# A change to a kernel

A Trainium2 kernel in raw Bass. Each change is traced through the code before it is run; then its result is given, and at the end why.

## The inputs

From the reference program:

~~~python
kernel_name = 'mk_flamingo_gated_d1_seqx_r8_e5e71d'
~~~

The reference program's inputs, by name, type and shape:

~~~text
x: float32 [32, 128, 128]
ctx_2048: float32 [32, 128, 256]
mask_BxS2_fk1: float32 [32, 128]
g_xattn: float32 [1]
g_ffn: float32 [1]
L0_xattn_W_src: float32 [256, 256]
L0_xattn_b_src: float32 [256]
L0_xattn_W_tgt: float32 [128, 128]
L0_xattn_b_tgt: float32 [128]
L0_xattn_W_out: float32 [128, 256]
L0_xattn_b_out: float32 [128]
L0_ffn_router_w: float32 [8, 128]
L0_ffn_w1: float32 [8, 128, 512]
L0_ffn_w2: float32 [8, 512, 128]
~~~

## The kernel

This version passes the check below. Parts that the changes do not touch are left out, as marked.

~~~python
from contextlib import ExitStack
import concourse.bass as bass
from concourse import mybir
F32 = mybir.dt.float32
BF16 = mybir.dt.bfloat16
U32 = mybir.dt.uint32
I32 = mybir.dt.int32
F32R = mybir.dt.float32r
ALU = mybir.AluOpType
ACT = mybir.ActivationFunctionType
AX = mybir.AxisListType
BATCH = 32
T = 128
D = 128
SRC = 256
FCH = SRC // 128
HEADS = 8
HD = D // HEADS
HALF = HEADS // 2
VPAD = 32
EXPERTS = 8
HID = 512
HCH = HID // 128
GROUP = 4
GROUPS = BATCH // GROUP
EPS = 1e-5
SCALE = float(HD) ** -0.5
MASKED = 1e30
LAG_PROJ = 4
LAG_SCORE = 6
LAG_PV = 7
LAG_O = 8
LAG_OUT = 3
LAG_ROUTE = 4
LAG_SEND = 5
STEADY = LAG_SEND
DRAINED = GROUPS + LAG_SEND
ROW = D + 2
# ... lines 39 to 41 left out
RING = 8
XRING = 4
LAG_UP = 2
LAG_HT = 3
LAG_DOWN = 4
SLOTS = -(-(PICKS // 128 + EXPERTS - 1) // RING) * RING
SPARE = SLOTS - PICKS // 128
NOWHERE = 1 << 20
W1_STEPS = range(2 * GROUP, 2 * GROUP + EXPERTS)
# ... lines 51 to 60 left out
def sequence(g, k, lag):
    n = GROUP * g + (k - lag)
    if isinstance(n, int) and not 0 <= n < BATCH:
        return None
    return n
def group(g, lag):
    n = g - lag
    if isinstance(n, int) and not 0 <= n < GROUPS:
        return None
    return n
def outbox(G):
    shared = GROUPS - LAG_ROUTE
    if not isinstance(G, int) or G <= shared:
        return 0, G
    i = (G - shared) % 2
    return i, (G - shared - i) // 2 + (shared if i == 0 else 0)
# ... lines 77 to 89 left out
def wait(eng, sem, value):
    if not isinstance(value, int) or value > 0:
        eng.wait_ge(sem, value)
def gated_cross_attention_moe(nc, x, ctxT, mask, weights, vectors, w1, w2, ident_c, tables_c,
                              integers_c, rows, picked, out):
    with ExitStack() as stack:
# ... lines 96 to 101 left out
        ident = sb("ident", [128, 128])
        tables = sb("tables", [128, HEADS + SLOTS + EXPERTS + 128 + EXPERTS * EXPERTS])
        headmask = tables[:, 0:HEADS]
# ... lines 105 to 111 left out
        strict_b = sb("strict_b", [128, 128], BF16)
        ones_b = sb("ones_b", [128, 128], BF16)
# ... lines 114 to 116 left out
        wsrc = wts[:, 0:FCH * SRC].rearrange("p (c o) -> p c o", c=FCH)
        wtgt = wts[:, FCH * SRC:FCH * SRC + D]
        wout = wts[:, FCH * SRC + D:FCH * SRC + 3 * D]
        router = wts[:, FCH * SRC + 3 * D:FCH * SRC + 3 * D + 128]
        bkey = wts[:, FCH * SRC + 3 * D + 128:FCH * SRC + 3 * D + 129]
# ... lines 122 to 126 left out
        wout_g = sb("wout_g", [128, 2, D])
        bout_g = sb("bout_g", [128, D])
        tgates = sb("tgates", [128, 2])
        w1s = sb("w1s", [128, EXPERTS, HID])
# ... lines 131 to 139 left out
        ctxs = sb("ctxs", [128, GROUP, FCH, T])
        xn = sb("xn", [128, GROUP, D])
        xnT = sb("xnT", [128, 2, T])
        kT = sb("kT", [128, 2, T])
        qT = sb("qT", [128, 2, T])
        kblk = sb("kblk", [128, 2, HEADS, T])
        vals = sb("vals", [128, 4, HEADS, VPAD])
        prob = sb("prob", [128, 2, HEADS, T])
        probT = sb("probT", [128, 2, HEADS, T])
        rowmax = sb("rowmax", [128, 2, HEADS])
        oT = sb("oT", [128, 2, T])
        rsum = sb("rsum", [128, 2, HEADS])
        on = sb("on", [128, GROUP, D])
        onT = sb("onT", [128, GROUP, T])
# ... lines 154 to 163 left out
        rs2 = sb("rs2", [128, GROUP])
        mr2 = sb("mr2", [128, GROUP])
        x2n = sb("x2n", [128, GROUP, D])
# ... lines 167 to 180 left out
        sel_b = sb("sel_b", [128, GROUP, EXPERTS], BF16)
        before = sb("before", [128, EXPERTS], BF16)
        picks = sb("picks", [128, EXPERTS])
# ... lines 184 to 187 left out
        xr = sb("xr", [128, 2, 2, GROUP, ROW])
# ... lines 189 to 202 left out
        w1h = sb("w1h", [128, EXPERTS, HID], F32R)
# ... lines 204 to 213 left out
        ps_score = [bank("ps_score0"), bank("ps_score1")]
        ps_pT = [bank("ps_pT0"), bank("ps_pT1")]
        ps_xT = bank("ps_xT")
        ps_proj = bank("ps_proj")
        ps_o = bank("ps_o")
        ps_tail = bank("ps_tail")
# ... lines 220 to 227 left out
        s_ffnw = sem("s_ffnw")
        s_x = sem("s_x")
        s_ctx = [sem(f"s_ctx{i}") for i in range(GROUP)]
# ... lines 231 to 233 left out
        s_setup = sem("s_setup")
        s_pad0 = sem("s_pad0")
        s_pen = sem("s_pen")
        s_late = sem("s_late")
# ... lines 238 to 245 left out
        s_xnT = sem("s_xnT")
        s_proj = sem("s_proj")
        s_k = sem("s_k")
        s_q = sem("s_q")
        s_v = sem("s_v")
        s_xo = sem("s_xo")
        s_kb = sem("s_kb")
        s_sc = sem("s_sc")
        s_max = sem("s_max")
        s_cen = sem("s_cen")
        s_exp = sem("s_exp")
        s_pT = sem("s_pT")
        s_pTs = sem("s_pTs")
        s_pv = sem("s_pv")
        s_oT = sem("s_oT")
        s_o = sem("s_o")
        s_rsum = sem("s_rsum")
        s_on = sem("s_on")
        s_onTp = sem("s_onTp")
        s_onT = sem("s_onT")
        s_oproj = sem("s_oproj")
# ... lines 267 to 271 left out
        s_mr2 = sem("s_mr2")
        s_x2n = sem("s_x2n")
        s_x2Tp = sem("s_x2Tp")
        s_x2nT = sem("s_x2nT")
        s_xr = sem("s_xr")
        s_lg = sem("s_lg")
        s_rt = sem("s_rt")
        s_lexp = sem("s_lexp")
        s_rank = sem("s_rank")
        s_pos = sem("s_pos")
        s_send = [sem(f"s_send{i}") for i in range(2)]
# ... lines 283 to 285 left out
        s_w1h = sem("s_w1h")
# ... lines 287 to 299 left out
        s_yb = [sem(f"s_yb{i}") for i in range(GROUPS)]
# ... lines 301 to 303 left out
        ROUTE = 23
        SELECTED = 18
        STATS = 2 * GROUP
        POS = 5
        SEND = 16 * 2 * GROUP
# ... lines 309 to 315 left out
        def flat(ap):
            return ap.rearrange("p a b -> p (a b)")
        def heads(ap):
            return ap.rearrange("p (h s) -> p h s", h=HALF)
# ... lines 320 to 323 left out
        def _(sp):
# ... lines 325 to 330 left out
            sp.dma_start(ident[:, :], ident_c).then_inc(s_ident, 16)
            sp.dma_start(wts[:, :], weights).then_inc(s_wts, 16)
            sp.dma_start(vecs[:, :], vectors.broadcast_to([128, 2 * D + 2])).then_inc(s_wts, 16)
            for b in range(2):
                sp.dma_start(ctxs[:, b, :, :], ctxT[:, b, :, :]).then_inc(s_ctx[b], 16)
            sp.dma_start(maskbc[:, 0:GT], mask_v[:, 0:GT].broadcast_to([128, GT])).then_inc(s_mask0, 16)
            sp.dma_start(tables[:, :], tables_c).then_inc(s_tables, 16)
            sp.dma_start(maskrow[:, :], mask_v).then_inc(s_tables, 16)
            for b in range(2, GROUP):
                sp.dma_start(ctxs[:, b, :, :], ctxT[:, b, :, :]).then_inc(s_ctx[b], 16)
            sp.wait_ge(s_x, 16)
            sp.dma_start(xs[:, GROUP:2 * GROUP, :], x_v[:, GROUP:2 * GROUP, :]).then_inc(s_x, 16)
            sp.dma_start(maskbc[:, GT:BATCH * T], mask_v[:, GT:BATCH * T]
                         .broadcast_to([128, BATCH * T - GT])).then_inc(s_mask, 16)
            sp.dma_start(integers[:, :], integers_c).then_inc(s_ints, 16)
            sp.dma_start(w1s[:, :, :], w1.rearrange("e d h -> d e h")).then_inc(s_ffnw, 16)
            def loads(g, next_x):
# ... lines 348 to 351 left out
                for b in range(GROUP):
                    sp.wait_ge(s_proj, GROUP * g + (b - GROUP + 1))
                    sp.dma_start(ctxs[:, b, :, :],
                                 ctxT[:, bass.ds(GROUP * g + b, 1), :, :]
                                 .rearrange("p o c t -> p (o c) t")).then_inc(s_ctx[b], 16)
# ... lines 357 to 359 left out
            for e in range(EXPERTS):
                sp.dma_start(w2s[:, e, :, :], w2[e, :, :].rearrange("(c p) d -> p c d", p=128)
                             ).then_inc(s_ffnw, 16)
            sp.wait_ge(s_pad0, 2)
            sp.dma_start(rows[EXPERTS * REGION:EXPERTS * REGION + 128 * SPARE, :]
                         .rearrange("(i p) c -> p i c", p=128),
                         padrow[:, :].unsqueeze(1).broadcast_to([128, SPARE, ROW])).then_inc(s_pads, 16)
# ... lines 367 to 372 left out
            for i, used in (outbox(GROUPS - 2), outbox(GROUPS - 1)):
                sp.wait_ge(s_send[i], SEND * (used + 1))
            def load(j, r, first):
                at = row_of(slot_row[0:1, j:j + 1] if isinstance(j, int)
# ... lines 377 to 387 left out
            for G in range(GROUPS):
                sp.dma_start(yb[G], picked_v[:, GROUP * G:GROUP * (G + 1), :, :]).then_inc(s_yb[G], 16)
            sp.wait_ge(s_out, 16 * GROUPS)
        @block.gpsimd
        def _(pool):
            nc.gpsimd.memset(minus_half[:, :], -0.5).then_inc(s_zero, 1)
            nc.gpsimd.memset(onesrow[:, :], 0.0).then_inc(s_zero, 1)
            nc.gpsimd.memset(vals[:, :, :, :], 0.0).then_inc(s_zero, 1)
# ... lines 396 to 398 left out
            nc.gpsimd.memset(vals[:, :, :, HD:HD + 1], 1.0).then_inc(s_pool0, 1)
            def step(g, k):
                G = group(g, 0)
                if k == 1 and G is not None:
# ... lines 403 to 408 left out
                    nc.gpsimd.tensor_tensor(mr1[:, :], nm1[:, :], rs1[:, :], ALU.mult).then_inc(s_mr1, 1)
                if isinstance(g, int) and (g, k) == (0, 2):
                    pool.wait_ge(s_tables, 32)
                    nc.gpsimd.tensor_scalar(penalty[0:1, :], maskrow[:, :], -1.0, MASKED,
                                            ALU.add, ALU.mult).then_inc(s_pen, 1)
                G = group(g, LAG_OUT)
                if k == 2 and G is not None:
                    pool.wait_ge(s_ln2, G + 1)
                    wait(pool, s_x2n, GROUP * G)
                    nc.gpsimd.tensor_tensor(rs2[:, :], ve2[:, :], minus_half[:, :],
                                            ALU.pow).then_inc(s_rs2, 1)
# ... lines 420 to 430 stand in the diff
                    for b in range(GROUP):
                        nc.gpsimd.indirect_dma_start(
# ... lines 433 to 447 stand in the diff
                        pool.wait_ge(s_setup, 2)
                    pool.wait_ge(s_xn, GROUP * G + GROUP)
                    nc.gpsimd.tensor_tensor(
                        xs[:, bass.ds(GROUP * G, GROUP), :], xs[:, bass.ds(GROUP * G, GROUP), :],
                        bout_g[:, :].unsqueeze(1).broadcast_to([128, GROUP, D]),
                        ALU.add).then_inc(s_xb, 1)
            bound = pool.to_reg(PICKS - 1)
            carriers = []
            def settled():
                carriers.append(None)
                c = len(carriers) % 32
                return nc.gpsimd.tensor_tensor(pscratch[0:1, c:c + 1], minus_half[0:1, 0:1],
                                               minus_half[0:1, 0:1], ALU.add)
            each_step(pool, step)
            def send(j, r):
# ... lines 463 to 465 left out
                nc.gpsimd.indirect_dma_start(
                    out=picked, out_offset=bass.IndirectOffsetOnAxis(
                        ap=xg[:, r, D + 1:D + 2].bitcast(I32), axis=0),
# ... lines 469 to 476 left out
        def _(act):
            act.wait_ge(s_wts, 32)
            nc.scalar.activation(tgates[:, :], gates, ACT.Tanh).then_inc(s_gate, 1)
            def normalise(G, seqs_of, dst, mr, rs, done):
                for b in seqs_of:
                    nc.scalar.activation(
                        dst[:, b, :], xs[:, bass.ds(GROUP * G + b, 1), :].rearrange("p o d -> p (o d)"),
                        ACT.Identity, bias=mr[:, b:b + 1], scale=rs[:, b:b + 1]).then_inc(done, 1)
            def step(g, k):
                n = sequence(g, k, LAG_PROJ)
                if n is not None:
                    act.wait_ge(s_xT, n + 1)
# ... lines 489 to 494 stand in the diff
                    wait(act, s_oproj, G)
                    nc.scalar.activation(flat(onT[:, :, :]), ps_tail[:, :], ACT.Copy).then_inc(s_onT, 1)
                if k == 3 and G is not None:
                    act.wait_ge(s_x2Tp, G + 1)
# ... lines 499 to 551 stand in the diff
                    wait(act, s_xT, GROUP * (G - 1) + 2)
                    normalise(G, range(2), xn, mr1, rs1, s_xn)
                if k == 3 and G is not None:
                    wait(act, s_xT, GROUP * G)
                    normalise(G, range(2, GROUP), xn, mr1, rs1, s_xn)
            each_step(act, step)
            def work(q, r):
                j = slot_of(q, r, 0)
                if j is not None:
                    act.wait_ge(f_xT, j + 1)
                    wait(act, f_up, j - XRING + 1)
                    nc.scalar.activation(xh[:, r % XRING, :], ps_x[r % 2][:, 0:128],
                                         ACT.Copy).then_inc(f_xh, 1)
                j = slot_of(q, r, LAG_UP)
                if j is not None:
# ... lines 567 to 569 left out
                    nc.scalar.activation(hid[:, i, :, :], heads(ps_score[i][:, :]),
                                         ACT.Gelu).then_inc(f_gelu, 1)
            each_slot(act, work)
            for G in range(GROUPS):
# ... lines 574 to 577 left out
        def _(dve):
# ... lines 579 to 583 left out
            def statistics(G, s, st, mv, ve, nm, done, used):
                wait(dve, used, GROUP * G)
# ... lines 586 to 594 left out
                nc.vector.tensor_scalar(nm[:, :], mv[:, :, 0], -1.0, None, ALU.mult).then_inc(done[0], 1)
                nc.vector.tensor_scalar(ve[:, :], mv[:, :, 1], EPS, None, ALU.add).then_inc(done[1], 1)
            def early_setup():
                dve.wait_ge(s_gate, 1)
                nc.vector.tensor_scalar(flat(wout_g[:, :, :]), wout, tgates[:, 0:1], None,
                                        ALU.mult).then_inc(s_setup, 1)
                nc.vector.tensor_scalar(bout_g[:, :], bout, tgates[:, 0:1], None,
                                        ALU.mult).then_inc(s_setup, 1)
            def late_setup():
                nc.vector.memset(padrow[:, 0:D], 0.0).then_inc(s_pad0, 1)
                nc.vector.memset(before[:, :], 0.0).then_inc(s_late, 1)
                nc.vector.memset(ones_b[:, :], 1.0).then_inc(s_late, 1)
                nc.vector.memset(rsum[:, :, :], 1.0).then_inc(s_late, 1)
                dve.wait_ge(s_tables, 32)
                dve.wait_ge(s_ints, 16)
                nc.vector.tensor_copy(padrow[:, D:ROW].bitcast(I32), padmeta).then_inc(s_pad0, 1)
                nc.vector.tensor_copy(strict_b[:, :], strict).then_inc(s_late, 1)
                nc.vector.tensor_scalar(regions[:, :], iota8, float(REGION), None, ALU.mult).then_inc(s_late, 1)
                dve.wait_ge(s_late, 5)
                settled()
            def routing(G):
                at = [0]
                def then(ins):
                    at[0] += 1
                    ins.then_inc(s_rt, 1)
                def done(count):
                    dve.wait_ge(s_rt, ROUTE * G + count)
                def per_expert(ap):
                    return ap.unsqueeze(2).broadcast_to([128, GROUP, EXPERTS])
                def first():
# ... lines 625 to 628 left out
                    then(nc.vector.tensor_tensor(lcen[:, :, :], logits, per_expert(lmax[:, :]),
                                                 ALU.subtract))
# ... lines 631 to 634 left out
                    then(nc.vector.tensor_reduce(lsum[:, :], lexp[:, :, :], AX.X, ALU.add))
# ... lines 636 to 644 left out
                    then(nc.vector.tensor_tensor(topp[:, :, :], top[:, :, 0:2],
                                                 linv[:, :].unsqueeze(2).broadcast_to([128, GROUP, 2]),
                                                 ALU.mult))
                def second():
                    assert at[0] == 14
                    experts = iota8.unsqueeze(1).broadcast_to([128, GROUP, EXPERTS])
                    done(13)
                    wait(dve, s_pos, POS * G)
# ... lines 653 to 656 left out
                    then(nc.vector.scalar_tensor_tensor(tsum[:, :], topp[:, :, 0], 1e-9, topp[:, :, 1],
                                                        ALU.add, ALU.add))
                    done(16)
                    then(nc.vector.tensor_tensor(sel_b[:, :, :], sel[:, 0, :, :], sel[:, 1, :, :],
                                                 ALU.add))
                    assert at[0] == SELECTED
# ... lines 663 to 665 left out
                    then(nc.vector.tensor_reduce(picks[:, :], sel_b[:, :, :].rearrange("p b e -> p e b"),
                                                 AX.X, ALU.add))
                    done(19)
                    then(nc.vector.tensor_scalar(tw[:, :], tinv[:, :], tgates[:, 1:2], None, ALU.mult))
                    box, used = outbox(G)
                    wait(dve, s_send[box], SEND * used)
                    then(nc.vector.tensor_copy(
                        xr[:, box, :, :, D + 1].bitcast(I32),
                        dest[:, bass.ds(GROUP * G, GROUP), :].rearrange("p b k -> p k b")))
                    done(21)
                    then(nc.vector.tensor_tensor(
                        xr[:, box, :, :, D].rearrange("p k b -> p b k"), topp[:, :, :],
                        tw[:, :].unsqueeze(2).broadcast_to([128, GROUP, 2]), ALU.mult))
# ... lines 679 to 703 stand in the diff
                    at[0] += 1
                    ins.then_inc(s_plan, 1)
                    dve.wait_ge(s_plan, at[0])
                dve.wait_ge(s_total, 1)
                then(nc.vector.tensor_copy(total[:, :], ps_tail[:, 0:EXPERTS]))
                then(nc.vector.tensor_tensor(prow[:, :], total[:, :], regions[:, :], ALU.add))
                then(nc.vector.tensor_copy(pad_row[:, :], prow[:, :]))
                then(nc.vector.tensor_scalar(srow[:, 0:BATCH], iota[:, 0:BATCH], 128.0, None, ALU.mult))
                then(nc.vector.tensor_tensor(
                    more[:, :, :], total[:, :].unsqueeze(2).broadcast_to([128, EXPERTS, BATCH]),
                    srow[:, 0:BATCH].unsqueeze(1).broadcast_to([128, EXPERTS, BATCH]), ALU.is_gt))
                then(nc.vector.tensor_reduce(nslots[:, :], more[:, :, :], AX.X, ALU.add))
                then(nc.vector.tensor_tensor(
                    upto[:, :, :], below,
                    nslots[:, :].unsqueeze(1).broadcast_to([128, EXPERTS, EXPERTS]), ALU.mult))
                then(nc.vector.tensor_reduce(ends[:, :], upto[:, :, :], AX.X, ALU.add))
                then(nc.vector.tensor_tensor(
                    past[:, :, :], iota[:, 0:SLOTS].unsqueeze(2).broadcast_to([128, SLOTS, EXPERTS]),
                    ends[:, :].unsqueeze(1).broadcast_to([128, SLOTS, EXPERTS]), ALU.is_ge))
                then(nc.vector.tensor_tensor(
                    gone[:, :, :], past[:, :, :],
                    nslots[:, :].unsqueeze(1).broadcast_to([128, SLOTS, EXPERTS]), ALU.mult))
                then(nc.vector.tensor_reduce(sexp[:, :], past[:, :, :], AX.X, ALU.add))
                then(nc.vector.tensor_reduce(sgone[:, :], gone[:, :, :], AX.X, ALU.add))
                then(nc.vector.tensor_tensor(srow[:, :], iota[:, 0:SLOTS], sgone[:, :], ALU.subtract))
                then(nc.vector.tensor_scalar(sgone[:, :], srow[:, :], 128.0, None, ALU.mult))
                then(nc.vector.scalar_tensor_tensor(slot_row[:, :], sexp[:, :], float(REGION),
                                                    sgone[:, :], ALU.mult, ALU.add))
                then(nc.vector.tensor_scalar(slot_exp[:, :], sexp[:, :], float(EXPERTS - 1), None,
                                             ALU.min))
# ... lines 734 to 742 stand in the diff
                    wait(dve, s_cen, 2 * (n - 1))
                    for h in range(2):
                        dve.wait_ge(s_sc, 2 * n + (h + 1))
# ... lines 746 to 760 stand in the diff
                    o3 = ps_o[:, 0:2 * T].rearrange("p (h c) -> p h c", c=VPAD)
                    dve.wait_ge(s_o, n + 1)
                    wait(dve, s_on, n - 1)
                    nc.vector.reciprocal(rsum[:, r, :], o3[:, :, HD]).then_inc(s_rsum, 1)
                    dve.wait_ge(s_rsum, n + 1)
                    wait(dve, s_onTp, g - LAG_O // GROUP)
                    nc.vector.tensor_tensor(
# ... lines 768 to 773 stand in the diff
                    cols = bass.ds(n * T, T)
                    if isinstance(n, int) and n in (0, GROUP):
                        dve.wait_ge(s_mask0 if n == 0 else s_mask, 16)
                    dve.wait_ge(s_k, n + 1)
                    wait(dve, s_sc, 2 * (n - 1))
                    nc.vector.scalar_tensor_tensor(qT[:, r, :], ps_proj[:, T:2 * T], bqry,
                                                   maskbc[:, cols], ALU.add, ALU.mult).then_inc(s_q, 1)
                    wait(dve, s_pv, n - 3)
                    nc.vector.tensor_tensor(
                        vals[:, (k - LAG_PROJ) % 4, :, 0:HD],
                        ps_proj[:, 2 * T:3 * T].rearrange("p (h c) -> p h c", c=HD),
                        bval.rearrange("p (h c) -> p h c", c=HD), ALU.add).then_inc(s_v, 1)
# ... lines 786 to 791 stand in the diff
                    statistics(G, s_st1, st1, mv1, ve1, nm1, (s_nm1, s_ln1), s_xn)
                G = group(g, LAG_OUT)
                if k == 1 and G is not None:
                    dve.wait_ge(s_oproj, G + 1)
                    wait(dve, s_xo, GROUP * G + GROUP)
                    x4 = xs[:, bass.ds(GROUP * G, GROUP), :]
                    nc.vector.tensor_tensor(x4, seqs(ps_tail[:, :]), x4, ALU.add).then_inc(s_x2, 1)
                    dve.wait_ge(s_x2, G + 1)
                    statistics(G, s_st2, st2, mv2, ve2, nm2, (s_nm2, s_ln2), s_x2n)
                G = group(g, LAG_ROUTE)
                if k == 2 and G is not None:
                    parts[:] = routing(G)
                    parts[0]()
                if isinstance(g, int) and (g, k) == (0, 1):
                    early_setup()
                if isinstance(g, int) and (g, k) == (1, 0):
                    late_setup()
                if isinstance(g, int) and GROUP * g + k in W1_STEPS:
                    e = GROUP * g + k - W1_STEPS[0]
                    dve.wait_ge(s_w1h, e + 1)
                    nc.vector.tensor_tensor(w1l[:, e, :], w1s[:, e, :], w1h[:, e, :].bitcast(F32),
                                            ALU.subtract).then_inc(s_w1l, 1)
            each_step(dve, step)
            plan()
            def work(q, r):
                j = slot_of(q, r, 0)
                if j is not None:
                    dve.wait_ge(f_xh, j + 1)
                    wait(dve, f_up, j - XRING + 1)
                    nc.vector.tensor_tensor(xl[:, r % XRING, :], ps_x[r % 2][:, 0:128],
                                            xh[:, r % XRING, :].bitcast(F32),
                                            ALU.subtract).then_inc(f_xl, 1)
                j = slot_of(q, r, LAG_HT)
                if j is not None:
# ... lines 826 to 828 left out
                    nc.vector.tensor_copy(hidT[:, i, :, :], heads(ps_pT[i][:, :])).then_inc(f_hTs, 1)
                j = slot_of(q, r, LAG_DOWN)
                if j is not None:
# ... lines 832 to 834 left out
                    nc.vector.tensor_scalar(yo[:, i, :], ps_y[i % 2][:, 0:D], xg[:, i, D:D + 1], None,
                                            ALU.mult).then_inc(f_y, 1)
            each_slot(dve, work)
            for G in range(GROUPS):
                x4 = xs[:, GROUP * G:GROUP * (G + 1), :]
                dve.wait_ge(s_yb[G], 16)
                nc.vector.tensor_tensor(x4, x4, yb[G][:, :, 0, :], ALU.add).then_inc(s_y1, 1)
                dve.wait_ge(s_y1, G + 1)
                nc.vector.tensor_tensor(x4, x4, yb[G][:, :, 1, :], ALU.add).then_inc(s_y2, 1)
        @block.tensor
        def _(pe):
            pe.wait_ge(s_ident, 16)
            def step(g, k):
                n = sequence(g, k, LAG_PROJ)
                if n is not None:
                    pe.wait_ge(s_xn, n + 1)
# ... lines 851 to 863 stand in the diff
                    if isinstance(n, int) and n == 0:
                        pe.wait_ge(s_pen, 1)
                    pe.wait_ge(s_q, n + 1)
                    pe.wait_ge(s_kb, n + 1)
                    for h in range(2):
                        wait(pe, s_cen, 2 * n + (h - 1))
                        nc.tensor.matmul(ps_score[h][:, :], qT[:, r, :],
                                         flat(kblk[:, r, HALF * h:HALF * (h + 1), :]),
                                         start=True, stop=False)
                        nc.tensor.matmul(ps_score[h][:, :], onesrow[:, :],
# ... lines 874 to 879 stand in the diff
                    wait(pe, s_x2, min(G + 2, GROUPS) if isinstance(G, int) else G + 2)
                    wait(pe, s_pos, POS * (G - 1) + 1)
                    for b in range(GROUP):
                        last = nc.tensor.matmul(ps_tail[:, b * 128:(b + 1) * 128], x2nT[:, b, :],
                                                router, start=True, stop=True)
                    last.then_inc(s_lg, 1)
                G = group(g, LAG_OUT)
                if k == 3 and G is not None:
                    pe.wait_ge(s_x2n, GROUP * G + GROUP)
                    wait(pe, s_rt, ROUTE * (G - 1) + 2)
# ... lines 890 to 954 stand in the diff
                    for b in range(GROUP - 1):
                        left = GROUP - 1 - b
                        nc.tensor.matmul(
                            ps_tail[:, EXPERTS * (b + 1):EXPERTS * GROUP], ones_b[:, :],
                            sel_b[:, b, :].unsqueeze(1).broadcast_to([128, left, EXPERTS]),
                            start=False, stop=False)
# ... lines 961 to 966 stand in the diff
                             stop=True).then_inc(s_total, 1)
            pe.wait_ge(s_ffnw, 16 * (1 + EXPERTS))
            pe.wait_ge(s_w1l, EXPERTS)
            pe.wait_ge(s_plan, PLAN)
            def experts_of(first, count):
                at = (slot_exp[0:1, first:first + count] if isinstance(first, int)
                      else slot_exp[0:1, bass.ds(first, count)])
                _, values = nc.values_load_multi_w_load_instructions(
                    at, engines=[mybir.EngineType.PE], min_val=0, max_val=EXPERTS - 1,
                    skip_runtime_bounds_check_because="the plan takes the minimum with the last expert")
                return [bass.ds(v, 1) for v in values]
            turn = {}
            def work(q, r):
                if r == 0:
                    first = RING * q - LAG_DOWN if not isinstance(q, int) or q > 0 else 0
                    last = SLOTS if isinstance(q, int) and q == SLOTS // RING else RING * q + RING - LAG_UP
                    count = RING - LAG_UP + LAG_DOWN if not isinstance(q, int) else last - first
                    turn["experts"] = experts_of(first, count)
                    turn["first"] = 0 if isinstance(q, int) and q == 0 else -LAG_DOWN
# ... lines 986 to 988 left out
                if j is not None:
                    pe.wait_ge(f_load[r], 2 * (j - r) + 16)
                    wait(pe, f_xl, j - 1)
                    nc.tensor.transpose(ps_x[r % 2][:, 0:128], xg[:, r, 0:D], ident[:, :]).then_inc(f_xT, 1)
                j = slot_of(q, r, LAG_UP)
                if j is not None:
# ... lines 995 to 998 left out
                    for a, w, first in ((xh, w1h, True), (xl, w1h, False), (xh, w1l, False)):
                        last = nc.tensor.matmul(ps_score[i][:, :], a[:, (r - LAG_UP) % XRING, :],
                                                w[:, e, :].rearrange("p o h -> p (o h)"),
                                                start=first, stop=(w is w1l))
                    last.then_inc(f_up, 1)
                j = slot_of(q, r, LAG_HT)
                if j is not None:
# ... lines 1006 to 1008 left out
                    for c in range(HCH):
                        last = nc.tensor.transpose(ps_pT[i][:, c * 128:(c + 1) * 128], hid[:, i, c, :],
                                                   ident[:, :])
                    last.then_inc(f_hT, 1)
                j = slot_of(q, r, LAG_DOWN)
                if j is not None:
# ... lines 1015 to 1018 left out
                    for c in range(HCH):
                        last = nc.tensor.matmul(ps_y[i][:, 0:D], hidT[:, i, c, :],
                                                w2s[:, e, c, :].rearrange("p o d -> p (o d)"),
                                                start=(c == 0), stop=(c == HCH - 1))
                    last.then_inc(f_down, 1)
# ... lines 1024 to 1063 left out
~~~

## The check

Each version is built for the chip and then run in the instruction-level simulator with its race detector on. The run must end, and the outputs must be finite and agree with the reference within bounds. A version can fail by a data race, a semaphore race, a deadlock, NaN or inf, wrong values, a read of memory that it has not written, or a refusal by the build. The simulator fills memory that was never written with NaN and refuses most reads of bytes that still belong to an earlier tile.

## Change 1, to the kernel above

~~~diff
--- before.py
+++ after.py
@@ -420,11 +420,20 @@
                     pool.wait_ge(s_rs2, G + 1)
                     pool.wait_ge(s_nm2, G + 1)
                     nc.gpsimd.tensor_tensor(mr2[:, :], nm2[:, :], rs2[:, :], ALU.mult).then_inc(s_mr2, 1)
+                n = sequence(g, k, LAG_PROJ)
+                if n is not None:
+                    r = (k - LAG_PROJ) % 2
+                    pool.wait_ge(s_k, n + 1)
+                    wait(pool, s_sc, 2 * (n - 1))
+                    nc.gpsimd.tensor_tensor(
+                        kblk[:, r, :, :], kT[:, r, :].unsqueeze(1).broadcast_to([128, HEADS, T]),
+                        headmask.unsqueeze(2).broadcast_to([128, HEADS, T]),
+                        ALU.mult).then_inc(s_kb, 1)
                 G = group(g, LAG_SEND)
                 pick = {1: 0, 3: 1}.get(k) if isinstance(G, int) and G == GROUPS - 3 else k
                 if pick in (0, 1) and G is not None:
                     i = outbox(G)[0]
-                    pool.wait_ge(s_pos, POS * G + 4)
+                    pool.wait_ge(s_pos, POS * G + POS)
                     pool.wait_ge(s_rt, ROUTE * G + ROUTE)
                     pool.wait_ge(s_xr, 2 * G + 2)
                     settled()
@@ -433,15 +442,6 @@
                             out=rows, out_offset=bass.IndirectOffsetOnAxis(
                                 ap=posi[:, i, pick, b:b + 1], axis=0),
                             in_=xr[:, i, pick, b, :], in_offset=None).then_inc(s_send[i], 16)
-                n = sequence(g, k, LAG_PROJ)
-                if n is not None:
-                    r = (k - LAG_PROJ) % 2
-                    pool.wait_ge(s_k, n + 1)
-                    wait(pool, s_sc, 2 * (n - 1))
-                    nc.gpsimd.tensor_tensor(
-                        kblk[:, r, :, :], kT[:, r, :].unsqueeze(1).broadcast_to([128, HEADS, T]),
-                        headmask.unsqueeze(2).broadcast_to([128, HEADS, T]),
-                        ALU.mult).then_inc(s_kb, 1)
                 G = group(g, 0)
                 if k == 3 and G is not None:
                     if isinstance(g, int) and g == 0:
@@ -489,6 +489,40 @@
                     wait(act, s_proj, n - 1)
                     nc.scalar.activation(xnT[:, (k - LAG_PROJ) % 2, :], ps_xT[:, 0:T],
                                          ACT.Copy).then_inc(s_xnT, 1)
+                G = group(g, LAG_ROUTE)
+                if k == 3 and G is not None:
+                    box, used = outbox(G)
+                    wait(act, s_send[box], SEND * used)
+                    for i in range(2):
+                        nc.scalar.activation(xr[:, box, i, :, 0:D], x2n[:, :, :],
+                                             ACT.Copy).then_inc(s_xr, 1)
+                G = group(g, LAG_OUT)
+                if k == 3 and G is not None:
+                    act.wait_ge(s_mr2, G + 1)
+                    wait(act, s_x2Tp, G)
+                    wait(act, s_xr, 2 * G)
+                    normalise(G, range(GROUP), x2n, mr2, rs2, s_x2n)
+                n = sequence(g, k, LAG_PV)
+                if n is not None:
+                    r = (k - LAG_PV) % 2
+                    wait(act, s_pv, n - 1)
+                    for h in range(2):
+                        act.wait_ge(s_pT, 2 * n + (h + 1))
+                        nc.scalar.activation(flat(probT[:, r, HALF * h:HALF * (h + 1), :]),
+                                             ps_pT[h][:, :], ACT.Copy).then_inc(s_pTs, 1)
+                n = sequence(g, k, LAG_SCORE)
+                if n is not None:
+                    r = (k - LAG_SCORE) % 2
+                    for h in range(2):
+                        act.wait_ge(s_cen, 2 * n + (h + 1))
+                        p = flat(prob[:, r, HALF * h:HALF * (h + 1), :])
+                        nc.scalar.activation(p, p, ACT.Exp, scale=SCALE).then_inc(s_exp, 1)
+                n = sequence(g, k, LAG_PROJ)
+                if n is not None:
+                    act.wait_ge(s_proj, n + 1)
+                    wait(act, s_kb, n - 1)
+                    nc.scalar.activation(kT[:, (k - LAG_PROJ) % 2, :], ps_proj[:, 0:T], ACT.Identity,
+                                         bias=bkey).then_inc(s_k, 1)
                 G = group(g, LAG_OUT)
                 if k == 0 and G is not None:
                     act.wait_ge(s_onTp, G + 1)
@@ -499,53 +533,20 @@
                     wait(act, s_lg, G)
                     nc.scalar.activation(flat(x2nT[:, :, :]), ps_tail[:, :],
                                          ACT.Copy).then_inc(s_x2nT, 1)
+                if isinstance(g, int) and GROUP * g + k in W1_STEPS:
+                    e = GROUP * g + k - W1_STEPS[0]
+                    act.wait_ge(s_ffnw, 16)
+                    nc.scalar.activation(w1h[:, e, :], w1s[:, e, :], ACT.Copy).then_inc(s_w1h, 1)
                 n = sequence(g, k, LAG_PV)
                 if n is not None:
-                    r = (k - LAG_PV) % 2
-                    wait(act, s_pv, n - 1)
-                    for h in range(2):
-                        act.wait_ge(s_pT, 2 * n + (h + 1))
-                        nc.scalar.activation(flat(probT[:, r, HALF * h:HALF * (h + 1), :]),
-                                             ps_pT[h][:, :], ACT.Copy).then_inc(s_pTs, 1)
-                n = sequence(g, k, LAG_SCORE)
-                if n is not None:
-                    r = (k - LAG_SCORE) % 2
-                    for h in range(2):
-                        act.wait_ge(s_cen, 2 * n + (h + 1))
-                        p = flat(prob[:, r, HALF * h:HALF * (h + 1), :])
-                        nc.scalar.activation(p, p, ACT.Exp, scale=SCALE).then_inc(s_exp, 1)
-                n = sequence(g, k, LAG_PROJ)
-                if n is not None:
-                    act.wait_ge(s_proj, n + 1)
-                    wait(act, s_kb, n - 1)
-                    nc.scalar.activation(kT[:, (k - LAG_PROJ) % 2, :], ps_proj[:, 0:T], ACT.Identity,
-                                         bias=bkey).then_inc(s_k, 1)
+                    act.wait_ge(s_pv, n + 1)
+                    wait(act, s_o, n)
+                    nc.scalar.activation(flat(oT[:, :, :]), ps_o[:, 0:2 * T], ACT.Copy).then_inc(s_oT, 1)
                 G = group(g, LAG_ROUTE)
-                if k == 2 and G is not None:
-                    box, used = outbox(G)
-                    wait(act, s_send[box], SEND * used)
-                    for i in range(2):
-                        nc.scalar.activation(xr[:, box, i, :, 0:D], x2n[:, :, :],
-                                             ACT.Copy).then_inc(s_xr, 1)
                 if k == 2 and G is not None:
                     act.wait_ge(s_rt, ROUTE * G + 2)
                     nc.scalar.activation(flat(lexp[:, :, :]), flat(lcen[:, :, :]),
                                          ACT.Exp).then_inc(s_lexp, 1)
-                if isinstance(g, int) and GROUP * g + k in W1_STEPS:
-                    e = GROUP * g + k - W1_STEPS[0]
-                    act.wait_ge(s_ffnw, 16)
-                    nc.scalar.activation(w1h[:, e, :], w1s[:, e, :], ACT.Copy).then_inc(s_w1h, 1)
-                G = group(g, LAG_OUT)
-                if k == 2 and G is not None:
-                    act.wait_ge(s_mr2, G + 1)
-                    wait(act, s_x2Tp, G)
-                    wait(act, s_xr, 2 * G)
-                    normalise(G, range(GROUP), x2n, mr2, rs2, s_x2n)
-                n = sequence(g, k, LAG_PV)
-                if n is not None:
-                    act.wait_ge(s_pv, n + 1)
-                    wait(act, s_o, n)
-                    nc.scalar.activation(flat(oT[:, :, :]), ps_o[:, 0:2 * T], ACT.Copy).then_inc(s_oT, 1)
                 G = group(g, 0)
                 if k == 2 and G is not None:
                     act.wait_ge(s_mr1, G + 1)
@@ -679,25 +680,25 @@
                     done(ROUTE)
                     assert at[0] == ROUTE
                 return first, second
-            def position(G):
+            def place_picks(G):
                 dve.wait_ge(s_rank, G + 1)
-                box, used = outbox(G)
-                wait(dve, s_send[box], SEND * used)
                 nc.vector.tensor_tensor(
                     place[:, :, :], ps_tail[:, 0:GROUP * EXPERTS].rearrange("p (b e) -> p b e", b=GROUP),
                     regions[:, :].unsqueeze(1).broadcast_to([128, GROUP, EXPERTS]),
                     ALU.add).then_inc(s_pos, 1)
+            def position(G):
                 dve.wait_ge(s_pos, POS * G + 1)
                 nc.vector.tensor_tensor(
                     placed[:, :, :, :], sel[:, :, :, :],
                     place[:, :, :].unsqueeze(1).broadcast_to([128, 2, GROUP, EXPERTS]),
                     ALU.mult).then_inc(s_pos, 1)
+                nc.vector.tensor_tensor(before[:, :], before[:, :], picks[:, :], ALU.add).then_inc(s_pos, 1)
                 dve.wait_ge(s_pos, POS * G + 2)
                 nc.vector.tensor_reduce(pos[:, :, :], placed[:, :, :, :], AX.X, ALU.add).then_inc(s_pos, 1)
-                dve.wait_ge(s_pos, POS * G + 3)
+                box, used = outbox(G)
+                wait(dve, s_send[box], SEND * used)
+                dve.wait_ge(s_pos, POS * G + 4)
                 nc.vector.tensor_copy(posi[:, box, :, :], pos[:, :, :]).then_inc(s_pos, 1)
-                nc.vector.tensor_tensor(before[:, :], before[:, :], picks[:, :], ALU.add).then_inc(s_pos, 1)
-                dve.wait_ge(s_pos, POS * G + POS)
             def plan():
                 at = [0]
                 def then(ins):
@@ -734,9 +735,6 @@
                 assert at[0] == PLAN
             parts = []
             def step(g, k):
-                G = group(g, LAG_SEND)
-                if k == 0 and G is not None:
-                    position(G)
                 n = sequence(g, k, LAG_SCORE)
                 if n is not None:
                     r = (k - LAG_SCORE) % 2
@@ -746,15 +744,6 @@
                         nc.vector.tensor_reduce(rowmax[:, r, HALF * h:HALF * (h + 1)],
                                                 heads(ps_score[h][:, :]), AX.X, ALU.max
                                                 ).then_inc(s_max, 1)
-                    wait(dve, s_pT, 2 * (n - 1))
-                    for h in range(2):
-                        dve.wait_ge(s_max, 2 * n + (h + 1))
-                        nc.vector.tensor_tensor(
-                            prob[:, r, HALF * h:HALF * (h + 1), :], heads(ps_score[h][:, :]),
-                            rowmax[:, r, HALF * h:HALF * (h + 1)].unsqueeze(2)
-                            .broadcast_to([128, HALF, T]), ALU.subtract).then_inc(s_cen, 1)
-                if k == 3 and group(g, LAG_ROUTE) is not None:
-                    parts[1]()
                 n = sequence(g, k, LAG_O)
                 if n is not None:
                     r = (k - LAG_O) % 2
@@ -768,6 +757,18 @@
                         on[:, (k - LAG_O) % GROUP, :].rearrange("p (h c) -> p h c", c=HD),
                         o3[:, :, 0:HD], rsum[:, r, :].unsqueeze(2).broadcast_to([128, HEADS, HD]),
                         ALU.mult).then_inc(s_on, 1)
+                n = sequence(g, k, LAG_SCORE)
+                if n is not None:
+                    r = (k - LAG_SCORE) % 2
+                    wait(dve, s_pT, 2 * (n - 1))
+                    for h in range(2):
+                        dve.wait_ge(s_max, 2 * n + (h + 1))
+                        nc.vector.tensor_tensor(
+                            prob[:, r, HALF * h:HALF * (h + 1), :], heads(ps_score[h][:, :]),
+                            rowmax[:, r, HALF * h:HALF * (h + 1)].unsqueeze(2)
+                            .broadcast_to([128, HALF, T]), ALU.subtract).then_inc(s_cen, 1)
+                if k == 3 and group(g, LAG_ROUTE) is not None:
+                    parts[1]()
                 n = sequence(g, k, LAG_PROJ)
                 if n is not None:
                     r = (k - LAG_PROJ) % 2
@@ -786,6 +787,10 @@
                     dve.wait_ge(s_xb, g)
                     x1 = xs[:, bass.ds(n, 1), :].rearrange("p o d -> p (o d)")
                     nc.vector.tensor_tensor(x1, ps_proj[:, 3 * T:4 * T], x1, ALU.add).then_inc(s_xo, 1)
+                G = group(g, LAG_SEND)
+                if k == 0 and G is not None:
+                    place_picks(G)
+                    position(G)
                 G = group(g, 0)
                 if k == 0 and G is not None:
                     dve.wait_ge(s_x, 16 * (G + 1))
@@ -851,13 +856,6 @@
                     wait(pe, s_xnT, n)
                     nc.tensor.transpose(ps_xT[:, 0:T], xn[:, (k - LAG_PROJ) % GROUP, :],
                                         ident[:, :]).then_inc(s_xT, 1)
-                G = group(g, LAG_OUT)
-                if k == 1 and G is not None:
-                    pe.wait_ge(s_onT, G + 1)
-                    for b in range(GROUP):
-                        last = nc.tensor.matmul(ps_tail[:, b * D:(b + 1) * D], onT[:, b, :],
-                                                wout_g[:, 1, :], start=True, stop=True)
-                    last.then_inc(s_oproj, 1)
                 n = sequence(g, k, LAG_SCORE)
                 if n is not None:
                     r = (k - LAG_SCORE) % 2
@@ -874,6 +872,55 @@
                                          penalty[:, bass.ds(n * T, T)].unsqueeze(1)
                                          .broadcast_to([128, HALF, T]),
                                          start=False, stop=True).then_inc(s_sc, 1)
+                G = group(g, LAG_OUT)
+                if k == 1 and G is not None:
+                    pe.wait_ge(s_onT, G + 1)
+                    wait(pe, s_pos, POS * (G - 2) + 1)
+                    for b in range(GROUP):
+                        last = nc.tensor.matmul(ps_tail[:, b * D:(b + 1) * D], onT[:, b, :],
+                                                wout_g[:, 1, :], start=True, stop=True)
+                    last.then_inc(s_oproj, 1)
+                G = group(g, LAG_OUT)
+                if k == 0 and G is not None:
+                    pe.wait_ge(s_on, GROUP * G + GROUP)
+                    wait(pe, s_x2nT, G)
+                    for b in range(GROUP):
+                        last = nc.tensor.transpose(ps_tail[:, b * T:(b + 1) * T], on[:, b, :], ident[:, :])
+                    last.then_inc(s_onTp, 1)
+                n = sequence(g, k, LAG_O)
+                if n is not None:
+                    pe.wait_ge(s_oT, n + 1)
+                    for h in range(2):
+                        last = nc.tensor.transpose(ps_o[:, h * T:(h + 1) * T], oT[:, h, :], ident[:, :])
+                    last.then_inc(s_o, 1)
+                n = sequence(g, k, LAG_PV)
+                if n is not None:
+                    r = (k - LAG_PV) % 2
+                    for h in range(2):
+                        pe.wait_ge(s_exp, 2 * n + (h + 1))
+                        wait(pe, s_pTs, 2 * n + (h - 1))
+                        for j in range(HALF):
+                            last = nc.tensor.transpose(ps_pT[h][:, j * T:(j + 1) * T],
+                                                       prob[:, r, HALF * h + j, :], ident[:, :])
+                        last.then_inc(s_pT, 1)
+                n = sequence(g, k, LAG_PROJ)
+                if n is not None:
+                    r = (k - LAG_PROJ) % 2
+                    b = (k - LAG_PROJ) % GROUP
+                    pe.wait_ge(s_xnT, n + 1)
+                    pe.wait_ge(s_ctx[b], 16 * g)
+                    wait(pe, s_xo, n)
+                    if isinstance(n, int) and n == 0:
+                        pe.wait_ge(s_setup, 1)
+                    for c in range(FCH):
+                        nc.tensor.matmul(ps_proj[:, 0:T], wsrc[:, c, 0:D], ctxs[:, b, c, :],
+                                         start=(c == 0), stop=(c == FCH - 1))
+                    nc.tensor.matmul(ps_proj[:, T:2 * T], wtgt, xnT[:, r, :], start=True, stop=True)
+                    for c in range(FCH):
+                        nc.tensor.matmul(ps_proj[:, 2 * T:3 * T], ctxs[:, b, c, :], wsrc[:, c, D:2 * D],
+                                         start=(c == 0), stop=(c == FCH - 1))
+                    nc.tensor.matmul(ps_proj[:, 3 * T:4 * T], xnT[:, r, :], wout_g[:, 0, :],
+                                     start=True, stop=True).then_inc(s_proj, 1)
                 G = group(g, LAG_ROUTE)
                 if k == 2 and G is not None:
                     pe.wait_ge(s_x2nT, G + 1)
@@ -890,65 +937,12 @@
                     for b in range(GROUP):
                         last = nc.tensor.transpose(ps_tail[:, b * T:(b + 1) * T], x2n[:, b, :], ident[:, :])
                     last.then_inc(s_x2Tp, 1)
-                G = group(g, LAG_OUT)
+                G = group(g, LAG_SEND)
                 if k == 0 and G is not None:
-                    pe.wait_ge(s_on, GROUP * G + GROUP)
-                    wait(pe, s_x2nT, G)
-                    wait(pe, s_pos, POS * (G - 2) + 1)
-                    for b in range(GROUP):
-                        last = nc.tensor.transpose(ps_tail[:, b * T:(b + 1) * T], on[:, b, :], ident[:, :])
-                    last.then_inc(s_onTp, 1)
-                n = sequence(g, k, LAG_O)
-                if n is not None:
-                    pe.wait_ge(s_oT, n + 1)
-                    for h in range(2):
-                        last = nc.tensor.transpose(ps_o[:, h * T:(h + 1) * T], oT[:, h, :], ident[:, :])
-                    last.then_inc(s_o, 1)
-                n = sequence(g, k, LAG_PV)
-                if n is not None:
-                    r = (k - LAG_PV) % 2
-                    for h in range(2):
-                        pe.wait_ge(s_exp, 2 * n + (h + 1))
-                        wait(pe, s_pTs, 2 * n + (h - 1))
-                        for j in range(HALF):
-                            last = nc.tensor.transpose(ps_pT[h][:, j * T:(j + 1) * T],
-                                                       prob[:, r, HALF * h + j, :], ident[:, :])
-                        last.then_inc(s_pT, 1)
-                n = sequence(g, k, LAG_PROJ)
-                if n is not None:
-                    r = (k - LAG_PROJ) % 2
-                    b = (k - LAG_PROJ) % GROUP
-                    pe.wait_ge(s_xnT, n + 1)
-                    pe.wait_ge(s_ctx[b], 16 * g)
-                    wait(pe, s_xo, n)
-                    if isinstance(n, int) and n == 0:
-                        pe.wait_ge(s_setup, 1)
-                    for c in range(FCH):
-                        nc.tensor.matmul(ps_proj[:, 0:T], wsrc[:, c, 0:D], ctxs[:, b, c, :],
-                                         start=(c == 0), stop=(c == FCH - 1))
-                    nc.tensor.matmul(ps_proj[:, T:2 * T], wtgt, xnT[:, r, :], start=True, stop=True)
-                    for c in range(FCH):
-                        nc.tensor.matmul(ps_proj[:, 2 * T:3 * T], ctxs[:, b, c, :], wsrc[:, c, D:2 * D],
-                                         start=(c == 0), stop=(c == FCH - 1))
-                    nc.tensor.matmul(ps_proj[:, 3 * T:4 * T], xnT[:, r, :], wout_g[:, 0, :],
-                                     start=True, stop=True).then_inc(s_proj, 1)
-                n = sequence(g, k, LAG_PV)
-                if n is not None:
-                    r = (k - LAG_PV) % 2
-                    pe.wait_ge(s_pTs, 2 * n + 2)
-                    pe.wait_ge(s_v, n + 1)
-                    wait(pe, s_on, n)
-                    for h in range(HEADS):
-                        q = h % HALF
-                        last = nc.tensor.matmul(
-                            ps_o[VPAD * q:VPAD * (q + 1), (h // HALF) * T:(h // HALF + 1) * T],
-                            vals[:, (k - LAG_PV) % 4, h, :], probT[:, r, h, :], start=True, stop=True)
-                    last.then_inc(s_pv, 1)
-                G = group(g, LAG_ROUTE)
-                if k == 3 and G is not None:
                     pe.wait_ge(s_rt, ROUTE * G + SELECTED)
                     if isinstance(G, int) and G == 0:
                         pe.wait_ge(s_late, 5)
+                    pe.wait_ge(s_onT, min(G + 3, GROUPS) if isinstance(G, int) else G + 3)
                     pe.wait_ge(s_x2nT, min(G + 2, GROUPS) if isinstance(G, int) else G + 2)
                     nc.tensor.matmul(ps_tail[:, 0:GROUP * EXPERTS], strict_b[:, :], flat(sel_b[:, :, :]),
                                      start=True, stop=False)
@@ -961,6 +955,18 @@
                     nc.tensor.matmul(ps_tail[:, 0:GROUP * EXPERTS], ones_b[:, :],
                                      before[:, :].unsqueeze(1).broadcast_to([128, GROUP, EXPERTS]),
                                      start=False, stop=True).then_inc(s_rank, 1)
+                n = sequence(g, k, LAG_PV)
+                if n is not None:
+                    r = (k - LAG_PV) % 2
+                    pe.wait_ge(s_pTs, 2 * n + 2)
+                    pe.wait_ge(s_v, n + 1)
+                    wait(pe, s_on, n)
+                    for h in range(HEADS):
+                        q = h % HALF
+                        last = nc.tensor.matmul(
+                            ps_o[VPAD * q:VPAD * (q + 1), (h // HALF) * T:(h // HALF + 1) * T],
+                            vals[:, (k - LAG_PV) % 4, h, :], probT[:, r, h, :], start=True, stop=True)
+                    last.then_inc(s_pv, 1)
             each_step(pe, step)
             pe.wait_ge(s_pos, POS * GROUPS)
             nc.tensor.matmul(ps_tail[:, 0:EXPERTS], ones_b[:, :], before[:, :], start=True,
~~~

### Trace

1. The hunks, in order:
- Pool: the `kblk` block (`s_kb`) moves ahead of the send block. The send waits `s_pos` for `POS * G + POS` instead of `+ 4`.
- ACT: `xr` copy moves from k=2 to k=3; `x2n` normalise moves from k=2 to k=3. probT, Exp and kT move before onT/x2nT, w1h and oT follow them, lexp comes after oT.
- DVE: `position` is split into `place_picks` and `position`. The increments are now place, placed, before, pos, posi. The `s_send` wait moves to just before posi, and the closing wait is gone.
- DVE step: `position` goes from first to after `s_xo`. The `on` block goes between row maxima and subtraction.
- PE: scores precede oproj. Oproj takes the `s_pos` wait that the `on` transpose had. Rank matmuls move from LAG_ROUTE k=3 to LAG_SEND k=0, with a new `s_onT` wait, before the PV matmul.

2. Pool and DVE counts on `s_pos`, POS = 5. For G=0: place gives 1, placed 2, `before` 3, `pos` 4, `posi` 5. Does each wait reach its producer? `POS * G + 1` precedes placed, `POS * G + 2` precedes the reduce, and `POS * G + 4` precedes the copy. The `before` increment follows placed on the same engine, whose queue the Trainium skill calls strict FIFO, so 2 names placed. Pool's new target 5 names `posi`, matching the reordered count. For G=7 the values run 36 to 40, and `pe.wait_ge(s_pos, POS * GROUPS)` is 40, which covers the last `before`.

3. The closing wait is gone: can an overlap arise on DVE? The skill warns that program order alone does not make a same-engine read-after-write safe. For G+1, `place` is written after placed of G completed (wait +2). `before`, `placed` and `pos` are touched only after `POS * (G+1) + 1`, which implies every increment of G. `picks` and `sel` are rewritten in `second()` after `wait(dve, s_pos, POS * G)`. All closed.

4. `ps_tail` at a middle trip, g=6. PE (6,0): the `on` transpose of G=3 waits `s_x2nT` 3, so x2nT of index 2, the last content written at (5,3), has been read. The logits at (5,2) were read before x2Tp at (5,3), through `s_rt`. The old `s_pos` wait guarded rank written at (5,3). Rank of index 0 is now written at (5,0), and oproj at (5,1) waits `POS * (2 - 2) + 1` = 1, its reader. The removal closes.

5. Rank at (6,0), G=1: waits `s_rt` for 23+18, `s_onT` 4 and `s_x2nT` 3. `s_onT` 4 means onT of index 3, which is exactly the transpose just written. Oproj of G=3 at (6,1) waits `s_pos` 5*(3-2)+1 = 6, the place add of index 1. Bank reads and writes stay ordered.

6. The tail. g=10: rank G=5, `s_onT` min(8,8)=8; index 7 is transposed at (10,0). g=11: rank G=6 waits onT 8 and x2nT 8 (x2nT of index 7 at (10,3)). There is no oproj at g=11, but logits of G=7 at (11,2) wait `s_pos` 31, the place add of index 6. g=12: rank G=7 waits `s_rt` 179, after the logits were read. Then the total waits 40. Closed.

7. `STEADY = LAG_SEND` is 5, and `each_step` is left out. If g=5 is a loop value, `isinstance(G, int) and G == 0` is false for rank, so `pe.wait_ge(s_late, 5)` is not emitted. Are `strict_b`, `ones_b` and `before` then unordered? DVE runs `dve.wait_ge(s_late, 5)` in `late_setup` at (1,0), before any `s_rt` increment, and rank waits on `s_rt`. The order is transitive. Symbolic wait values at g=5 are oproj 1 and logits 1, none negative.

8. Is there a cycle at (g,0)? PE: score, `on` transpose, O transpose, prob transposes, projection, rank, PV. Rank needs onT from ACT at (g,0). Ahead of onT, ACT needs `s_xT`, `s_pT`, `s_cen` and `s_proj`, all supplied by PE before rank or by DVE before `place_picks`. ACT's oT needs `s_pv`, which comes after rank, but oT follows onT. DVE waits `s_rank` only after `on`, centring, qT, vals and `s_xo`. Rank's `s_rt` comes from DVE (g-1,3). No cycle.

9. DVE `on` before centring: it waits `s_o` from PE at the same step, which needs oT from ACT at the step before. `s_onTp` g-2 comes from PE (g,0), placed before the O transposes; that transpose needs `on` from DVE (g-1,3). PE's PV needs `s_on` n from DVE at the same step. Closed.

10. ACT at (g,3): xr of G=g-4 waits for sends of index g-5, issued by Pool at (g,0) and (g,1). For G=6 it waits `s_send[0]` 5 times SEND, indices 0 to 4. For G=7 it waits `s_send[1]` once, and index 5 is sent at (10,1) and (10,3), before (11,3). Closed.

11. xr reads x2n of g-4, which ACT normalised at (g-1,3). Is that read ordered? PE x2Tp waited for all four `s_x2n`, and ACT's x2nT at (g-1,3) waited `s_x2Tp`; ACT has passed that. The new normalise at (g,3) waits `s_xr` 2G, the two copies just issued, and `s_x2Tp` G. PE x2Tp at (g,3) waits this normalise, and ACT reaches it after only xnT and xr. Its `s_mr2` comes from Pool (g,2), where it precedes `kblk`. No loop.

12. lexp after oT at (g,2): oT waits `s_pv`; PE PV at that step follows the logits, and DVE has already issued `on` and centring before `first()` waits for the exponentials. Pool's early `kblk` waits only `s_k` and scores of the same step. A send at (g,0) waits `s_pos` 5G+5, `s_rt` from (g-1,3) and `s_xr` 2G+2 from (g-1,3). All reachable.

13. `before` across engines: DVE adds after `s_rank`, so rank of G has read it. Rank of G+1 waits `s_rt` SELECTED, which lies behind `wait(dve, s_pos, POS * G)` for that group and so behind the addition. `sel_b` is rewritten behind the same wait. `posi` is rewritten after `s_send` for its box.

14. No operand changed form, dtype or engine, and no buffer was added. The riskiest new access is the rank matmul into `ps_tail` at k=0, between the `on` transpose and oproj. It is closed by `pe.wait_ge(s_onT, min(G + 3, GROUPS) ...)` before it and `wait(pe, s_pos, POS * (G - 2) + 1)` after it. No fault was found; the remaining doubt lies in the left-out lines. The forecast is a pass.

Verdict before the run: it passes the check (chance of passing: 91 in 100).

### Result

The version passed the check.

## Why change 1 passed

A near version deadlocked:

~~~text
DeadlockException: Deadlock detected!
simulate(): machine quiescent with 15 timeline(s) still parked — deadlock:
  Core 0: PE waits for DVE, DVE waits for PE.
  The program has branches, so an instruction said to be still to come may never run.
  Core 0: PE is stuck at I-4116 (Matmult, kernel.py:957): s_pos (Sem162) is 0 and must be >= 1. DVE I-2334 (TensorTensor, kernel.py:685) would add 1, but comes 5 instructions after I-2325, where DVE is stuck; 29 more instructions would add to it.
[cut]
~~~

From that version to this one (the hunks that bear on the fault; 2 others are left out):

~~~diff
--- before.py
+++ after.py
@@ -875,28 +873,19 @@
                                          .broadcast_to([128, HALF, T]),
                                          start=False, stop=True).then_inc(s_sc, 1)
-                G = group(g, LAG_SEND)
-                if k == 0 and G is not None:
-                    pe.wait_ge(s_rt, ROUTE * G + SELECTED)
-                    if isinstance(G, int) and G == 0:
-                        pe.wait_ge(s_late, 5)
-                    pe.wait_ge(s_x2nT, min(G + 2, GROUPS) if isinstance(G, int) else G + 2)
-                    nc.tensor.matmul(ps_tail[:, 0:GROUP * EXPERTS], strict_b[:, :], flat(sel_b[:, :, :]),
-                                     start=True, stop=False)
-                    for b in range(GROUP - 1):
-                        left = GROUP - 1 - b
-                        nc.tensor.matmul(
-                            ps_tail[:, EXPERTS * (b + 1):EXPERTS * GROUP], ones_b[:, :],
-                            sel_b[:, b, :].unsqueeze(1).broadcast_to([128, left, EXPERTS]),
-                            start=False, stop=False)
-                    nc.tensor.matmul(ps_tail[:, 0:GROUP * EXPERTS], ones_b[:, :],
-                                     before[:, :].unsqueeze(1).broadcast_to([128, GROUP, EXPERTS]),
-                                     start=False, stop=True).then_inc(s_rank, 1)
                 G = group(g, LAG_OUT)
                 if k == 1 and G is not None:
                     pe.wait_ge(s_onT, G + 1)
+                    wait(pe, s_pos, POS * (G - 2) + 1)
                     for b in range(GROUP):
                         last = nc.tensor.matmul(ps_tail[:, b * D:(b + 1) * D], onT[:, b, :],
                                                 wout_g[:, 1, :], start=True, stop=True)
                     last.then_inc(s_oproj, 1)
+                G = group(g, LAG_OUT)
+                if k == 0 and G is not None:
+                    pe.wait_ge(s_on, GROUP * G + GROUP)
+                    wait(pe, s_x2nT, G)
+                    for b in range(GROUP):
+                        last = nc.tensor.transpose(ps_tail[:, b * T:(b + 1) * T], on[:, b, :], ident[:, :])
+                    last.then_inc(s_onTp, 1)
                 n = sequence(g, k, LAG_O)
                 if n is not None:
@@ -949,12 +938,22 @@
                         last = nc.tensor.transpose(ps_tail[:, b * T:(b + 1) * T], x2n[:, b, :], ident[:, :])
                     last.then_inc(s_x2Tp, 1)
-                G = group(g, LAG_OUT)
+                G = group(g, LAG_SEND)
                 if k == 0 and G is not None:
-                    pe.wait_ge(s_on, GROUP * G + GROUP)
-                    wait(pe, s_x2nT, G)
-                    wait(pe, s_pos, POS * (G - 2) + 1)
-                    for b in range(GROUP):
-                        last = nc.tensor.transpose(ps_tail[:, b * T:(b + 1) * T], on[:, b, :], ident[:, :])
-                    last.then_inc(s_onTp, 1)
+                    pe.wait_ge(s_rt, ROUTE * G + SELECTED)
+                    if isinstance(G, int) and G == 0:
+                        pe.wait_ge(s_late, 5)
+                    pe.wait_ge(s_onT, min(G + 3, GROUPS) if isinstance(G, int) else G + 3)
+                    pe.wait_ge(s_x2nT, min(G + 2, GROUPS) if isinstance(G, int) else G + 2)
+                    nc.tensor.matmul(ps_tail[:, 0:GROUP * EXPERTS], strict_b[:, :], flat(sel_b[:, :, :]),
+                                     start=True, stop=False)
+                    for b in range(GROUP - 1):
+                        left = GROUP - 1 - b
+                        nc.tensor.matmul(
+                            ps_tail[:, EXPERTS * (b + 1):EXPERTS * GROUP], ones_b[:, :],
+                            sel_b[:, b, :].unsqueeze(1).broadcast_to([128, left, EXPERTS]),
+                            start=False, stop=False)
+                    nc.tensor.matmul(ps_tail[:, 0:GROUP * EXPERTS], ones_b[:, :],
+                                     before[:, :].unsqueeze(1).broadcast_to([128, GROUP, EXPERTS]),
+                                     start=False, stop=True).then_inc(s_rank, 1)
                 n = sequence(g, k, LAG_PV)
                 if n is not None:
~~~

The easiest place to break is k=0 of a LAG_SEND trip, where four users share `ps_tail`: the `on` transpose, ACT's `onT` copy, the rank matmuls and DVE's place add. DVE's `on` multiply first runs `wait(dve, s_onTp, g - LAG_O // GROUP)`. At g=5 this needs 3, the increment of PE's transpose for G=2 at the same step. DVE reaches `place_picks` only later.

The near version issued rank first and kept `wait(pe, s_pos, POS * (G - 2) + 1)` on that transpose. The wait is 1 at G=2, and only the place add can supply it. The message shows that wait at 0, with place still ahead of the stuck DVE. DVE's own wait is not named. It is likely the `s_onTp` wait, which closes the cycle.

The passing version transposes `on` with no `s_pos` wait and issues rank afterwards. `pe.wait_ge(s_onT, ...)` with G + 3 holds rank until ACT has copied the transposes out: 3 at g=5. The `s_pos` wait now stands on oproj at k=1, after DVE can reach place. Oproj at (g-1,1) thus also covers the next transpose at (g,0), since place of the older group has then read the bank. At the tail, where no oproj follows, the logits' `POS * (G - 1) + 1` does this at g=11, and the total matmul's wait for `POS * GROUPS` does it after g=12. The rule is in the code: no wait may need an increment queued behind an instruction that waits back for work at or behind that wait.

On a chip. No chip run of this version is shown, and a pass in the simulator leaves that open.

The trace in hindsight. The forecast was right. Steps 8 and 9 decided it. Step 9 places the `s_onTp` producer at PE (g,0), ahead of the O transposes and with its own input from DVE (g-1,3). Step 8 notes that DVE meets `s_rank` only after `on`. Steps 4 to 6 close the overwrite of `ps_tail`, with 6, 31 and 179 confirmed on recount. Step 7 rests partly on the left-out `each_step`, and step 14 leaves the left-out lines as a doubt. The pass settles both for the simulator only.

To carry over. When work on a shared PSUM bank is reordered across engines, check for each wait that its producer is not queued behind an instruction that waits for the waiter, and that each dropped overwrite guard survives on the overwrite itself or on an earlier instruction of the same engine.
